# A change to a kernel

A Trainium2 kernel in raw Bass for eight cores. Each change is traced through the code before it is run; then its result is given, and at the end why.

## The inputs

The reference program's inputs, by name, type and shape, before any split over the cores:

~~~text
x: float32 [16, 128, 256]
ctx_2048: float32 [16, 128, 256]
mask_1x1x2048x2048_if1: int32 [1, 1, 256, 256]
mask_BxS2_bk0: bool [16, 128]
L0_attn_slope_rate: float32 [16, 1, 1]
L0_attn_w_qkv: float32 [6144, 256]
L0_attn_w_gate: float32 [2048, 256]
L0_attn_w_out: float32 [256, 2048]
L0_attn_norm_w: float32 [2048]
L0_xattn_wq: float32 [128, 128]
L0_xattn_bq: float32 [128]
L0_xattn_wk: float32 [128, 128]
L0_xattn_bk: float32 [128]
L0_xattn_wv: float32 [128, 128]
L0_xattn_bv: float32 [128]
L0_xattn_wo: float32 [128, 128]
L0_xattn_bo: float32 [128]
L0_ffn_gate_w: float32 [8, 256]
L0_ffn_shared_wg: float32 [352, 256]
L0_ffn_shared_wu: float32 [352, 256]
L0_ffn_shared_wd: float32 [256, 352]
L0_ffn_exp_wg: float32 [8, 176, 256]
L0_ffn_exp_wu: float32 [8, 176, 256]
L0_ffn_exp_wd: float32 [8, 256, 176]
L1_attn_Wq: float32 [256, 2048]
L1_attn_Wk: float32 [256, 1024]
L1_attn_Wv: float32 [256, 1024]
L1_attn_Wg: float32 [256, 8]
L1_attn_Wc: float32 [2048, 256]
L1_attn_bc: float32 [256]
L1_xattn_wq: float32 [256, 2048]
L1_xattn_wk: float32 [256, 512]
L1_xattn_wv: float32 [256, 512]
L1_xattn_wo: float32 [2048, 256]
L1_xattn_wk_ctx: float32 [256, 512]
L1_xattn_wv_ctx: float32 [256, 512]
L1_xattn_q_norm_w: float32 [128]
L1_xattn_k_norm_w: float32 [128]
L1_ffn_W_router: float32 [256, 8]
L1_ffn_W_gate: float32 [256, 688]
L1_ffn_W_up: float32 [256, 688]
L1_ffn_W_down: float32 [688, 256]
L1_ffn_sA_gate: float32 [256, 8]
L1_ffn_sB_gate: float32 [8, 688]
L1_ffn_sA_up: float32 [256, 8]
L1_ffn_sB_up: float32 [8, 688]
L1_ffn_sA_down: float32 [688, 8]
L1_ffn_sB_down: float32 [8, 256]
L1_ffn_A_gate: float32 [8, 256, 8]
L1_ffn_B_gate: float32 [8, 8, 688]
L1_ffn_A_up: float32 [8, 256, 8]
L1_ffn_B_up: float32 [8, 8, 688]
L1_ffn_A_down: float32 [8, 688, 8]
L1_ffn_B_down: float32 [8, 8, 256]
L1_ffn_expert_bias: float32 [8]
L2_attn_Wq: float32 [256, 32, 64]
L2_attn_bq: float32 [32, 64]
L2_attn_Wk: float32 [256, 8, 64]
L2_attn_bk: float32 [8, 64]
L2_attn_Wv: float32 [256, 8, 64]
L2_attn_bv: float32 [8, 64]
L2_attn_Wo: float32 [32, 64, 256]
L2_attn_bo: float32 [256]
L2_attn_sinks: float32 [32]
L2_ffn_A: float32 [8, 64, 256]
L2_ffn_Bw: float32 [8, 256, 64]
L2_ffn_Wg: float32 [8, 256]
L3_attn_Ws: float32 [256, 32]
L3_attn_Wa: float32 [256, 32]
L3_attn_Wo: float32 [256, 256]
L3_attn_bo: float32 [256]
L3_ffn_gate_w: float32 [16, 256]
L3_ffn_w1: float32 [16, 352, 256]
L3_ffn_w2: float32 [16, 256, 176]
L3_ffn_shared_w1: float32 [704, 256]
L3_ffn_shared_w2: float32 [256, 352]
~~~

## The kernel

This version passes the check below. Parts that the changes do not touch are left out, as marked.

~~~python
from contextlib import ExitStack
import concourse.bass as bass
import numpy as np
from concourse import mybir
F32 = mybir.dt.float32
F32R = mybir.dt.float32r
I32 = mybir.dt.int32
U8 = mybir.dt.uint8
ALU = mybir.AluOpType
ACT = mybir.ActivationFunctionType
AX = mybir.AxisListType.X
P = 128
B = 2
D = 256
KD = D // P
N = B * P
# ... lines 17 to 33 left out
class Core:
    def __init__(self, nc, ctx, dram):
# ... lines 36 to 41 left out
        self.bank = [ctx.enter_context(nc.psum_tensor(f"bank{i}", [P, 512], F32)) for i in range(8)]
        self.bank_n = [b[:, 0:N] for b in self.bank]
# ... lines 44 to 55 left out
        self.ident = self.constant("ident")
    def sb(self, name, shape, dt=F32, ctx=None):
        return (ctx or self.ctx).enter_context(self.nc.sbuf_tensor(name, shape, dt))
    def sem(self, name):
        self.sems_used += 1
        return self.shared_sems[self.sems_used - 1]
# ... lines 62 to 69 left out
    def weights(self, name):
        base = WEIGHT_BASE.get(name, 0)
        out = {}
        for part, lo, hi in WEIGHT_PARTS[name]:
            out[part] = self.arena[:, base + lo:base + hi]
        return out
    def load(self, eng, name):
# ... lines 77 to 79 left out
        if name == "L0a":
            first = width - HEAD_PAIRS * PAIR_SIZE + 6 * P
            pieces = [(self.first_loaded, first), (self.pair_loaded[0], PAIR_SIZE - 6 * P)]
            lo = 0
            for loaded, size in pieces + [(self.pair_loaded[r], PAIR_SIZE) for r in range(1, HEAD_PAIRS)]:
                eng.dma_start(self.arena[:, base + lo:base + lo + size], self.dram["w_L0a"][:, lo:lo + size]).then_inc(loaded, 16)
                lo += size
            return
        eng.dma_start(self.arena[:, base:base + width], self.dram[f"w_{name}"]).then_inc(self.weights_loaded[name], 16)
    def work(self, name):
        return self.carver(self.arena, *WORK[name])
    def exact_work(self):
        return self.carver(self.exact_parts, 0, EXACT_SIZE)
    def carver(self, area, lo, hi):
        taken = [lo]
        def carve(*shape):
            size = int(np.prod(shape))
            a = area[:, taken[0]:taken[0] + size]
            taken[0] += size
            assert taken[0] <= hi, (taken[0], hi)
            if len(shape) == 2:
                return a.rearrange("p (a b) -> p a b", a=shape[0])
            if len(shape) == 3:
# ... lines 103 to 114 stand in the diff
    return a.bitcast(F32R)
# ... lines 116 to 122 stand in the diff
        s["stats_done"], s["mv_done"], s["rstd_done"], s["xn_done"], s["turned"], s["features_done"])
    turned_bank = [core.bank[b][:, 0:D].rearrange("p (k t) -> p k t", k=KD) for b in range(B)]
    of_sequence = lambda a, b: a[:, :, b * P:(b + 1) * P]
    def vector(dve):
        nc.vector.memset(half, -0.5)
        dve.wait_ge(core.x_loaded, 16)
        nc.vector.bn_stats(stats[:, 0, :], core.x[:, 0, :]).then_inc(stats_done, 1)
        for b in range(B):
            dve.wait_ge(stats_done, b + 1)
            nc.vector.bn_aggr(mv[:, b, :], stats[:, b, :]).then_inc(mv_done, 1)
            if b + 1 < B:
                nc.vector.bn_stats(stats[:, b + 1, :], core.x[:, b + 1, :]).then_inc(stats_done, 1)
            dve.wait_ge(mv_done, b + 1)
            nc.vector.tensor_scalar(rstd[:, b:b + 1], mv[:, b, 1:2], LN_EPS, None, ALU.add).then_inc(s["eps_done"], 1)
        for b in range(B):
            dve.wait_ge(rstd_done, b + 1)
# ... lines 139 to 144 stand in the diff
                nc.vector.tensor_tensor(exact(of_sequence(s["xl"], b)), turned_bank[b], of_sequence(s["xh"], b),
                                        ALU.subtract).then_inc(features_done, 1)
    def gpsimd(pool):
        for b in range(B):
            pool.wait_ge(s["eps_done"], b + 1)
            nc.gpsimd.tensor_tensor(rstd[:, b:b + 1], rstd[:, b:b + 1], half[:, b:b + 1], ALU.pow).then_inc(rstd_done, 1)
    def tensor(pe):
        pe.wait_ge(core.const_loaded, 16)
        keep_clock(core)
        for b in range(B):
            pe.wait_ge(xn_done, b + 1)
            for k in range(KD):
                last = nc.tensor.transpose(turned_bank[b][:, k, :], xn[:, b, k * P:(k + 1) * P], core.ident)
            last.then_inc(turned, 1)
    def scalar(act):
        for b in range(B):
            act.wait_ge(turned, b + 1)
            if "xh" in s:
                nc.scalar.activation(exact(of_sequence(s["xh"], b)), turned_bank[b], ACT.Copy).then_inc(s["xh_done"], 1)
            else:
                nc.scalar.activation(core.xnT[:, :, b, :], turned_bank[b], ACT.Copy).then_inc(features_done, 1)
    return vector, gpsimd, tensor, scalar
def norm_state(core, name, carve, turn_to_features=True, exact_carve=None):
    names = ["stats_done", "mv_done", "eps_done", "rstd_done", "xn_done", "turned", "features_done"]
    s = {n: core.sem(f"{name}_{n}") for n in names + (["xh_done"] if exact_carve else [])}
# ... lines 170 to 177 left out
class SplitWeights:
    def __init__(self, core, name, weights, exact_carve):
        self.nc, self.weights, self.width = core.nc, weights, weights.shape[1] // KD
        self.high, self.low = exact_carve(KD * self.width), exact_carve(KD * self.width)
        self.high_done, self.done = core.sem(f"{name}_high_done"), core.sem(f"{name}_split_done")
    def split(self, dve):
        self.nc.vector.tensor_copy(exact(self.high), self.weights).then_inc(self.high_done, 1)
        dve.wait_ge(self.high_done, 1)
        self.nc.vector.tensor_tensor(exact(self.low), self.weights, self.high, ALU.subtract).then_inc(self.done, 1)
    def multiply(self, pe, out, s):
        pe.wait_ge(self.done, 1)
        columns = lambda part, k: exact(part[:, k * self.width:(k + 1) * self.width])
# ... lines 190 to 199 left out
                last = self.nc.tensor.matmul(out[:, b, :], exact(s["xl"])[:, k, b * P:(b + 1) * P], columns(self.high, k),
                                             start=False, stop=(k == KD - 1), skip_group_check=True)
        return last
def lightning_attention(core):
# ... lines 204 to 208 left out
    QKG, V = 3 * KD * P, KD * 2 * P
    AT = {"qkg0": (0, QKG), "v": (QKG, QKG + V), "qkg1": (QKG + V, 2 * QKG + V), "out": (2 * QKG + V, 2 * QKG + 2 * V)}
    SLOTS = 2
    block = core.sublayer()
    sem = lambda name: core.sem(f"L0a_{name}")
    carve, exact_carve = core.work("L0a"), core.exact_work()
    s = norm_state(core, "L0a", carve, exact_carve=exact_carve)
    xh, xl = exact(s["xh"]), exact(s["xl"])
    wh, wl = exact_carve(SLOTS, 2 * QKG + 2 * V), exact_carve(SLOTS, 2 * QKG + 2 * V)
# ... lines 218 to 223 left out
    q_bank, k_bank, _, g_bank, s_bank, o_bank = core.bank_n[0:6]
    v_bank, y_bank = core.bank[2][:, :], core.bank[6][:, :]
    def high(r, part):
        lo, hi = AT[part]
        return exact(wh[:, r % SLOTS, lo:hi])
    def low(r, part):
# ... lines 230 to 232 left out
    wh_done, wl_qkg_done, wl_vo_done = sem("wh_done"), sem("wl_qkg_done"), sem("wl_vo_done")
    q_made, k_made, v_made, g_made = sem("q_made"), sem("k_made"), sem("v_made"), sem("g_made")
# ... lines 235 to 238 left out
    ssq_made, msq_done, rms_done, y_made = sem("ssq_made"), sem("msq_done"), sem("rms_done"), sem("y_made")
    n_vector, n_gpsimd, n_tensor, n_scalar = normalise(core, s)
    over_tokens = lambda a: a.rearrange("p (b t) -> p b t", b=B)
    @block.gpsimd
    def _(pool):
        nc.gpsimd.memset(zeros, 0.0)
        n_gpsimd(pool)
        def rest(r, part):
            pool.wait_ge(wh_done, 4 * r + (2 if part == "v" else 4))
            lo, hi = AT[part]
            nc.gpsimd.tensor_tensor(low(r, part), pairs[:, r, lo:hi], wh[:, r % SLOTS, lo:hi],
                                    ALU.subtract).then_inc(wl_vo_done, 1)
# ... lines 251 to 284 left out
        for step in range(H + 2):
# ... lines 286 to 381 left out
        for step in range(H + 1):
# ... lines 383 to 415 left out
        def rest(h):
            lo, hi = AT[f"qkg{h % 2}"]
            dve.wait_ge(wh_done, 4 * (h // 2) + (1 if h % 2 == 0 else 3))
            nc.vector.tensor_tensor(low(h // 2, f"qkg{h % 2}"), pairs[:, h // 2, lo:hi], wh[:, h // 2 % SLOTS, lo:hi],
                                    ALU.subtract).then_inc(wl_qkg_done, 1)
# ... lines 421 to 449 left out
def channel_cross_attention(core):
# ... lines 451 to 453 left out
    SM, PT = 6, 12
# ... lines 455 to 458 left out
    SCALE = 1.0 / float(np.sqrt(np.float32(C)))
    w = core.weights("L0x")
    block = core.sublayer()
    sem = lambda name: core.sem(f"L0x_{name}")
    carve = core.work("L0x")
# ... lines 464 to 467 left out
    exact_carve = core.exact_work()
# ... lines 469 to 479 left out
    bank = core.bank
# ... lines 481 to 494 left out
    inverted, oT_done, y_made, y_added = sem("inverted"), sem("oT_done"), sem("y_made"), sem("y_added")
    n_vector, n_gpsimd, _, _ = normalise(core, s, tokens=q_all)
    both = lambda a: a.rearrange("p b d -> p (b d)")
# ... lines 498 to 522 left out
    def _(pe):
# ... lines 524 to 565 left out
        for step in range(made_at(SEQS - 1) + 6):
# ... lines 567 to 598 left out
            if step >= O_LAG and (step - O_LAG) % 2 == 0 and step <= made_at(SEQS - 1):
# ... lines 600 to 606 left out
                for kh in range(2):
                    for g in range(4):
                        left = v_one[:, m % 2, kh, 32 * g:32 * g + 32] if part == 0 else v_mask(n)
# ... lines 610 to 620 left out
    def _(act):
        act.wait_ge(core.weights_loaded["L0x"], 16)
        for i in range(B):
            act.wait_ge(proj_made, i + 1)
            bias = w["bk"] if i == 0 else w["bq"]
# ... lines 626 to 639 left out
        for step in range(UNITS + PT_LAG):
# ... lines 641 to 653 left out
            if step < UNITS:
# ... lines 655 to 658 left out
                for half in range(2):
                    last = nc.scalar.activation(probs[:, u % SM, half * D:(half + 1) * D],
                                                sm[:, u % SM, half * D:(half + 1) * D], ACT.Exp,
                                                bias=peak_neg[:, u % SM, half:half + 1], scale=-1.0)
                last.then_inc(exp_done, 1)
    @block.vector
    def _(dve):
# ... lines 666 to 687 left out
        for j in range(B // 2):
            dve.wait_ge(v_made, j + 1)
            nc.vector.tensor_tensor(v_all[:, 2 * j:2 * j + 2, :].rearrange("p b (h c) -> p (b h) c", h=2),
                                    t_bank[1][:, :].rearrange("p (a c) -> p a c", a=4), bv, ALU.add).then_inc(v_done, 1)
# ... lines 692 to 699 left out
        def add_to_x(i):
            dve.wait_ge(y_made, i + 1)
            xb = core.x[:, i, :]
            nc.vector.scalar_tensor_tensor(out=xb, in0=o_bank[i][:, 0:D], scalar=w["bo"], in1=xb,
                                           op0=ALU.add, op1=ALU.add).then_inc(y_added if i < SEQS - 1 else core.sublayer_done, 1)
        for step in range(made_at(SEQS - 1) + 8):
# ... lines 706 to 711 left out
            if 1 <= step <= UNITS:
                u = step - 1
                dve.wait_ge(masked, u + 1)
                for half in range(2):
                    part = sm[:, u % SM, half * D:(half + 1) * D]
                    last = nc.vector.tensor_tensor_reduce(out=part, in0=part, in1=fill[:, half * D:(half + 1) * D],
                                                          scale=1.0, scalar=3e38, op0=ALU.add, op1=ALU.min,
                                                          accum_out=peak_neg[:, u % SM, half:half + 1])
                last.then_inc(peak_done, 1)
            for i in range(SEQS):
                if step in (made_at(i) + 1, made_at(i) + 2):
                    invert_sums(i, step - made_at(i) - 1)
                if step == made_at(i) + 3:
                    normalise_heads(i)
                if step == made_at(i) + 7:
# ... lines 727 to 738 stand in the diff
        sem("logits_made"), sem("scored"), sem("route_step"), sem("share_done"), sem("share_turned"), sem("shareT_done"))
    logits = logits_bank[:, 0:B * E].rearrange("p (b e) -> p b e", b=B)
    gate_split = SplitWeights(core, name, gate, exact_carve)
    def logits_tensor(pe):
        gate_split.multiply(pe, logits, s).then_inc(logits_made, 1)
# ... lines 744 to 751 stand in the diff
            act.wait_ge(logits_made, 1)
            nc.scalar.activation(score, logits, ACT.Sigmoid).then_inc(scored, 1)
        else:
            act.wait_ge(step_done, 3)
# ... lines 756 to 762 stand in the diff
            done[0] += 1
# ... lines 764 to 810 stand in the diff
        step(nc.vector.tensor_copy(exact(share_parts[:, :, 0:R]), share))
        nc.vector.tensor_tensor(exact(share_parts[:, :, R:2 * R]), share, share_parts[:, :, 0:R],
                                ALU.subtract).then_inc(share_done, 1)
    return shareT, shareT_done, gate_split, (vector, logits_tensor, share_tensor, score_scalar, share_scalar)
# ... lines 815 to 845 stand in the diff
            core.load(sp, what)
# ... lines 847 to 890 stand in the diff
                out = y_bank[:, j * D:(j + 1) * D]
                nc.tensor.matmul(out, exact(hh[:, i % 2, tokens]), high, start=(i == 0 and j == 0), stop=False,
                                 skip_group_check=True)
# ... lines 894 to 905 stand in the diff
            if i == 0:
                act.wait_ge(core.weights_loaded[name], 16)
# ... lines 908 to 980 stand in the diff
    experts(core, "L0f", 8, 2, "sigmoid", 14, 11, scale=2.5, floor=1e-20)
def experts_2(core):
    experts(core, "L2f", 8, 1, "softmax", 4, 4, gated=False, scale=4.0)
def experts_3(core):
    experts(core, "L3f", 16, 6, "softmax", 25, 22)
LOADS = {"L0f": ["L1a"], "L1x": ["L1f"], "L1f": ["L2a"], "L2a": ["L2f", "L3a"], "L2x": ["L3f"], "L2f": [], "L3a": [],
         "L3x": ["L3sel"], "L3f": []}
def power_attention(core):
    nc, HQ, HK, OFFSET, EPS = core.nc, 16, 8, 6.906768, 1e-6
    SCALE = 1.0 / 128 ** 0.5
    w = core.weights("L1a")
# ... lines 992 to 995 left out
    C_SLOTS = 3
    block = core.sublayer()
    sem = lambda n: core.sem(f"L1a_{n}")
    carve, exact_carve = core.work("L1a"), core.exact_work()
    s = norm_state(core, "L1a", carve, exact_carve=exact_carve)
    xh, xl = exact(s["xh"]), exact(s["xl"])
# ... lines 1002 to 1011 left out
    on_bank, y_bank, v_bank = core.bank[4:6], (core.bank[2][:, :], core.bank[6][:, :]), core.bank[7][:, :]
# ... lines 1013 to 1015 left out
    causalT, ones = core.constant("causalT"), core.constant("ones")
    over_t = lambda m: m.unsqueeze(1).to_broadcast([P, B, P])
    by_token = lambda m: m.rearrange("p (j t) -> p j t", j=B)
    g_made, gate_step, exp0_done, soft_done, log_done, cum_made, cum_done = (
        sem("g_made"), sem("gate_step"), sem("exp0_done"), sem("soft_done"), sem("log_done"), sem("cum_made"), sem("cum_done"))
# ... lines 1021 to 1028 left out
    zh_done, zl_done, y_made, x_step = sem("zh_done"), sem("zl_done"), sem("y_made"), sem("x_step")
    n_vector, n_gpsimd, n_tensor, n_scalar = normalise(core, s)
# ... lines 1031 to 1051 left out
        for step in range(HQ + 2):
# ... lines 1053 to 1060 left out
    def _(pe):
# ... lines 1062 to 1074 left out
        for step in range(HQ + 4):
# ... lines 1076 to 1105 left out
            if step < HQ and step % 4 == 1:
# ... lines 1107 to 1111 left out
                high, low = (exact(part[:, r % 2, :]).rearrange("p (k n) -> p k n", k=KD) for part in (v_high, v_low))
# ... lines 1113 to 1170 left out
        nc.scalar.activation(soft, soft, ACT.Ln, bias=1.0).then_inc(soft_done, 1)
        round_v(0)
        for step in range(HQ + 2):
# ... lines 1174 to 1247 left out
        for step in range(HQ + 4):
# ... lines 1249 to 1303 left out
    sem = lambda n: core.sem(f"L1x_{n}")
    carve = core.work("L1x")
# ... lines 1306 to 1310 left out
    sums = carve(2, 24)
    qT, kT, v = carve(2, 16, P), carve(2, 4, 2 * P), carve(2, 2, 512)
    sm, probs, pT, oT = s["xn"].rearrange("p (a b) d -> p a (b d)", a=2), carve(2, 512), carve(2, 512), carve(2, 256)
    peak, peak_neg, total = carve(2, 2), carve(2, 2), carve(2, 2)
# ... lines 1315 to 1317 left out
    p_bank, x_bank, s_bank, t_bank, o_bank, y_bank = (
        core.bank[0:2], core.bank[2], core.bank[3], core.bank[4], core.bank[5], core.bank[6:8])
# ... lines 1320 to 1328 left out
    p_turned, pT_done, o_made, oT_done, y_made = (
        sem("p_turned"), sem("pT_done"), sem("o_made"), sem("oT_done"), sem("y_made"))
    n_vector, n_gpsimd, n_tensor, n_scalar = normalise(core, s)
# ... lines 1332 to 1340 left out
        for step in range(LEAD + NU):
# ... lines 1342 to 1378 left out
        for step in range(STEPS):
# ... lines 1380 to 1447 left out
        for step in range(LEAD + NU + LAG_O):
# ... lines 1449 to 1502 left out
        for step in range(LEAD + NU):
# ... lines 1504 to 1557 left out
def sink_attention(core):
# ... lines 1559 to 1571 left out
    SM = 3
    block = core.sublayer()
    sem = lambda n: core.sem(f"L2a_{n}")
    carve = core.work("L2a")
# ... lines 1576 to 1580 left out
    peak, sinks, sink_part, total = carve(2, 8), carve(32), carve(2, 8), carve(2, 8)
    p_bank, x_bank, s_bank, t_bank, o_bank, y_bank = (
        core.bank[0], core.bank[1], core.bank[2:4], core.bank[4:6], core.bank[6], core.bank[7])
# ... lines 1584 to 1590 left out
    p_turned, pT_done, o_made, oT_done, y_made, y_read, bias_added = (
        sem("p_turned"), sem("pT_done"), sem("o_made"), sem("oT_done"), sem("y_made"), sem("y_read"), sem("bias_added"))
    n_vector, n_gpsimd, n_tensor, n_scalar = normalise(core, s)
# ... lines 1594 to 1601 left out
        for step in range(STEPS):
# ... lines 1603 to 1620 left out
        for step in range(STEPS):
# ... lines 1622 to 1688 left out
        for step in range(STEPS):
# ... lines 1690 to 1713 left out
    def _(dve):
# ... lines 1715 to 1733 left out
        for step in range(STEPS):
            if step < NP:
# ... lines 1736 to 1739 left out
                else:
                    r = ROPES.index(n)
                    bias = w["bk"] if kind == "k" else w["bq"][:, 512 * int(kind[1]):512 * int(kind[1]) + 512]
# ... lines 1743 to 1777 left out
            if step == SLOT[3]:
                dve.wait_ge(s["xn_done"], B)
                nc.vector.tensor_tensor(core.x[:, :, :], core.x[:, :, :], w["bo"].unsqueeze(1).to_broadcast([P, B, D]), ALU.add).then_inc(bias_added, 1)
# ... lines 1781 to 1783 left out
def lora_experts(core):
    nc, CH, R = core.nc, 6, 72
    w = core.weights("L1f")
    IN, DOWN = 2 * KD * P, D + R
    W, SLOTS, ROUTES = IN + DOWN, 4, 9
    chunk_w = w["chunks"].rearrange("p (c f) -> p c f", c=CH)
    block = core.sublayer()
    sem = lambda n: core.sem(f"L1f_{n}")
    carve, exact_carve = core.work("L1f"), core.exact_work()
    s = norm_state(core, "L1f", carve, exact_carve=exact_carve)
    xh, xl = exact(s["xh"]), exact(s["xl"])
# ... lines 1795 to 1801 stand in the diff
    factor, low_gate, low_up, low_down = (carve(N)[0:R, :] for _ in range(4))
    silu, h = carve(2, N), carve(2, N)
    g_bank, u_bank, y_bank = core.bank_n[0:2], core.bank_n[2:4], core.bank[6]
    a_bank, b_bank, factor_bank = (core.bank_n[n][0:R, :] for n in (4, 5, 6))
    select_done, wh_done, wl_done, ah_done, al_done = (
        sem("select_done"), sem("wh_done"), sem("wl_done"), sem("ah_done"), sem("al_done"))
    low_made, factor_made, chunk_down, low_down_made = sem("low_made"), sem("factor_made"), sem("chunk_down"), sem("low_down_made")
    factor_done, low_done, low_down_done = sem("factor_done"), sem("low_done"), sem("low_down_done")
    g_made, u_made, silu_done, h_done = sem("g_made"), sem("u_made"), sem("silu_done"), sem("h_done")
    hh_done, hl_done, y_made = sem("hh_done"), sem("hl_done"), sem("y_made")
    n_vector, n_gpsimd, n_tensor, n_scalar = normalise(core, s)
    @block.sync
    def _(sp):
        for what in LOADS["L1f"]:
            core.load(sp, what)
    @block.gpsimd
    def _(pool):
        n_gpsimd(pool)
        def rest(c):
            pool.wait_ge(wh_done, c + 1)
            nc.gpsimd.tensor_tensor(exact(wl[:, c % SLOTS, :]), chunk_w[:, c, :], wh[:, c % SLOTS, :], ALU.subtract).then_inc(wl_done, 1)
        rest(0)
        pool.wait_ge(ah_done, 1)
        nc.gpsimd.tensor_tensor(exact(al), w["a_in"], ah, ALU.subtract).then_inc(al_done, 1)
# ... lines 1826 to 1828 left out
    def _(pe):
        def three_passes(bank, high, low, stop, width=P):
# ... lines 1831 to 1837 left out
        def wide(c):
            if c >= 2:
                pe.wait_ge(h_done, c - 1)
            pe.wait_ge(wl_done, c + 1)
# ... lines 1842 to 1844 left out
        def low_rank(c):
            columns = slice(c * P, (c + 1) * P)
            nc.tensor.matmul(g_bank[c % 2], w["b_gate"][0:R, columns], low_gate, start=False, stop=True).then_inc(g_made, 1)
            nc.tensor.matmul(u_bank[c % 2], w["b_up"][0:R, columns], low_up, start=False, stop=True).then_inc(u_made, 1)
        def down(c):
            pe.wait_ge(hh_done, c + 1)
            pe.wait_ge(hl_done, c + 1)
            high, low = exact(wh[:, c % SLOTS, IN:W]), exact(wl[:, c % SLOTS, IN:W])
            h_high, h_low = exact(hh[:, c % 2, :]), exact(hl[:, c % 2, :])
            nc.tensor.matmul(a_bank, high[:, D:DOWN], h_high, start=(c == 0), stop=False)
            nc.tensor.matmul(a_bank, low[:, D:DOWN], h_high, start=False, stop=False)
            last = nc.tensor.matmul(a_bank, high[:, D:DOWN], h_low, start=False, stop=(c == CH - 1))
            if c == CH - 1:
                last.then_inc(low_down_made, 1)
            for j in range(B):
                tokens, out = slice(j * P, (j + 1) * P), y_bank[:, j * D:(j + 1) * D]
                nc.tensor.matmul(out, h_high[:, tokens], high[:, 0:D], start=(c == 0 and j == 0), stop=False, skip_group_check=True)
                nc.tensor.matmul(out, h_high[:, tokens], low[:, 0:D], start=False, stop=False, skip_group_check=True)
                last = nc.tensor.matmul(out, h_low[:, tokens], high[:, 0:D], start=False, stop=False, skip_group_check=True)
            last.then_inc(chunk_down, 1)
        n_tensor(pe)
        logits_tensor(pe)
        wide(0)
        pe.wait_ge(al_done, 1)
        for bank, at in ((a_bank, 0), (b_bank, KD * R)):
            last = three_passes(bank, exact(ah[:, at:at + KD * R]), exact(al[:, at:at + KD * R]), stop=True, width=R)
        last.then_inc(low_made, 1)
        wide(1)
# ... lines 1873 to 1879 stand in the diff
                low_rank(c)
            if 1 <= c < CH - 1:
                wide(c + 1)
            if c >= 1:
                down(c - 1)
        pe.wait_ge(low_down_done, 1)
        for j in range(B):
            last = nc.tensor.matmul(y_bank[:, j * D:(j + 1) * D], low_down[:, j * P:(j + 1) * P],
                                    w["b_down"][0:R, :], start=False, stop=True, skip_group_check=True)
        last.then_inc(y_made, 1)
    @block.scalar
    def _(act):
        def round_chunk(c):
            if c >= SLOTS:
                act.wait_ge(chunk_down, c - SLOTS + 1)
            nc.scalar.activation(exact(wh[:, c % SLOTS, :]), chunk_w[:, c, :], ACT.Copy).then_inc(wh_done, 1)
        act.wait_ge(core.weights_loaded["L1f"], 16)
        round_chunk(0)
# ... lines 1898 to 1904 stand in the diff
        act.wait_ge(factor_made, 1)
        nc.scalar.copy(factor, factor_bank).then_inc(factor_done, 1)
        for c in range(CH + 1):
            if c < CH:
                act.wait_ge(g_made, c + 1)
                if c >= 2:
                    act.wait_ge(h_done, c - 1)
                nc.scalar.activation(silu[:, c % 2, :], g_bank[c % 2], ACT.Silu).then_inc(silu_done, 1)
            if c >= 1:
                act.wait_ge(h_done, c)
                if c >= 3:
                    act.wait_ge(chunk_down, c - 2)
                nc.scalar.activation(exact(hh[:, (c - 1) % 2, :]), h[:, (c - 1) % 2, :], ACT.Copy).then_inc(hh_done, 1)
# ... lines 1918 to 1920 left out
    def _(dve):
        dve.wait_ge(core.weights_loaded["L1f"], 16)
        gate_split.split(dve)
        n_vector(dve)
        for _ in r_vector(dve):
# ... lines 1926 to 1930 left out
        for c in range(CH + 1):
            if c < CH:
                dve.wait_ge(silu_done, c + 1)
                dve.wait_ge(u_made, c + 1)
                if c >= 2:
                    dve.wait_ge(hl_done, c - 1)
                nc.vector.tensor_tensor(h[:, c % 2, :], u_bank[c % 2], silu[:, c % 2, :], ALU.mult).then_inc(h_done, 1)
            if c >= 1:
                dve.wait_ge(hh_done, c)
# ... lines 1940 to 1947 left out
def token_attention(core, name):
    nc = core.nc
    own = name == "L3a"
    SCALE = 1.0 / float(np.sqrt(32)) if own else 1.0 / 16
    w = core.weights(name)
    block = core.sublayer()
    sem = lambda n: core.sem(f"{name}_{n}")
    carve = core.work(name)
    s = norm_state(core, name, carve)
    sm, pT = carve(B, P), carve(B, P)
    peak, total = carve(B), carve(B)
    s_bank, v_bank, t_bank, y_bank = core.bank[0:2], core.bank[2:4], core.bank[4:6], core.bank[6:8]
# ... lines 1960 to 1968 left out
    inverted, p_done, p_turned, pT_done, y_made, b_added = (
        sem("inverted"), sem("p_done"), sem("p_turned"), sem("pT_done"), sem("y_made"), sem("b_added"))
    n_vector, n_gpsimd, n_tensor, n_scalar = normalise(core, s)
# ... lines 1972 to 2079 left out
def column_cross_attention(core):
    nc = core.nc
    SCALE = 1.0 / 16
    block = core.sublayer()
    sem = lambda n: core.sem(f"L3x_{n}")
    carve = core.work("L3x")
# ... lines 2086 to 2088 left out
    peak, total = carve(B, 2), carve(B, 2)
    s_bank, y_bank = core.bank[2:4], core.bank[4:6]
    scores_made, peak_done, peak_negated, exp_done = sem("scores_made"), sem("peak_done"), sem("peak_negated"), sem("exp_done")
    inverted, p_done, y_made = sem("inverted"), sem("p_done"), sem("y_made")
    n_vector, n_gpsimd, _, _ = normalise(core, s, tokens=xn)
# ... lines 2094 to 2216 left out
def arrays_of(i):
    T = np.transpose
# ... lines 2219 to 2236 left out
    hidden = lambda e, sh, f: rows(wide(np.concatenate([T(e.reshape(-1, D)), T(sh)], 1), f)).reshape(P, KD, -1, P)
    down = lambda e, sh: rows(np.concatenate([e.transpose(0, 2, 1).reshape(-1, D), T(sh)], 0)).reshape(P, -1, D)
# ... lines 2239 to 2281 left out
    rank = lambda a, sh: np.concatenate([a.transpose(1, 0, 2).reshape(a.shape[1], -1), sh], 1)
# ... lines 2283 to 2301 left out
        core = Core(nc, ctx, dram)
# ... lines 2303 to 2310 left out
        for first, end in zip(PARTS, (*PARTS[1:], len(core.sublayers))):
# ... lines 2312 to 2345 left out
    shared = arrays_of(inputs)
# ... lines 2347 to 2356 left out
~~~

## The check

Each version is built for the chip and then run in the instruction-level simulator with its race detector on. The run must end, and the outputs must be finite and agree with the reference within bounds. A version can fail by a data race, a semaphore race, a deadlock, NaN or inf, wrong values, a read of memory that it has not written, or a refusal by the build. The simulator fills memory that was never written with NaN and refuses most reads of bytes that still belong to an earlier tile.

## Change 1, to the kernel above

~~~diff
--- before.py
+++ after.py
@@ -103,12 +103,12 @@
                 return a.rearrange("p (a b c) -> p a b c", a=shape[0], b=shape[1])
             return a
         return carve
-ARENA = 37212
+ARENA = 37167
 WORK = {"L0a": (0, 9000), "L0x": (0, 22300), "L0f": (0, 9000), "L1a": (0, 9000), "L1x": (0, 17250), "L1f": (24500, ARENA),
         "L2a": (17200, 33690), "L2x": (0, 4600), "L2f": (0, 4600), "L3a": (0, 4600), "L3x": (0, 4600), "L3f": (0, 4600)}
-WEIGHT_BASE = {"L0a": 9000, "L0x": 34521, "L0f": 22300, "L1a": 9000, "L1x": 24500, "L1f": 17250, "L2a": 3600,
+WEIGHT_BASE = {"L0a": 9000, "L0x": 34476, "L0f": 22300, "L1a": 9000, "L1x": 24500, "L1f": 17250, "L2a": 3600,
                "L2f": 33690, "L3a": 36270, "L3f": 4600, "L3sel": 24000}
-EXACT_SIZE = 12288
+EXACT_SIZE = 12352
 HEAD_PAIRS = 8
 PAIR_SIZE = 10 * D
 def exact(a):
@@ -116,7 +116,7 @@
 def keep_clock(core):
     for _ in range(WARM):
         core.nc.tensor.matmul(core.bank[1][:, D:D + P], core.ident, core.ident, start=True, stop=True)
-def normalise(core, s, tokens=None):
+def normalise(core, s, tokens=None, before_low=None):
     nc = core.nc
     mv, rstd, half, xn, stats = s["mv"], s["rstd"], s["half"], s["xn"], s["stats"]
     stats_done, mv_done, rstd_done, xn_done, turned, features_done = (
@@ -139,6 +139,8 @@
             out = xn[:, b, :] if tokens is None else tokens[:, b, :]
             nc.vector.tensor_scalar(out, core.x[:, b, :], mv[:, b, 0:1], rstd[:, b:b + 1],
                                     ALU.subtract, ALU.mult).then_inc(xn_done, 1)
+        if before_low is not None:
+            before_low(dve)
         if "xl" in s:
             for b in range(B):
                 dve.wait_ge(s["xh_done"], b + 1)
@@ -727,12 +729,13 @@
                     add_to_x(i)
 def router(core, name, E, top, kind, s, gate, carve, exact_carve, bias=None, scale=1.0, floor=0.0, ones=0):
     nc = core.nc
+    R, KEPT = E + ones, E + 8 - top
+    BLANK, TAKEN = -2e38, -3e38
     logits_bank, turn_bank = core.bank[7][:, 0:N], core.bank[7][:, N:2 * N]
-    R = E + ones
-    score, chosen_by, rank, total = carve(B, E), carve(B, E), carve(B, E), carve(B)
-    share = carve(B, R)
-    share_parts, shareT = exact_carve(B, 2 * R), exact_carve(N)
-    ahead = carve(B * E * (E + 1))
+    of_psum = lambda at, n: core.bank[7][:, at:at + B * n].rearrange("p (b n) -> p b n", b=B)
+    score, left, kept, share, sums = of_psum(32, E), of_psum(64, KEPT), of_psum(112, E), of_psum(144, R), core.bank[7][:, 178:178 + B]
+    listed, best, total = carve(B, KEPT), carve(B, 8), carve(B)
+    share_parts, shareT = exact_carve(B, P), exact_carve(N)
     assert kind == "sigmoid" or scale == 2.0 ** round(np.log2(scale))
     sem = lambda n: core.sem(f"{name}_{n}")
     logits_made, scored, step_done, share_done, share_turned, shareT_done = (
@@ -744,8 +747,7 @@
     def share_tensor(pe):
         pe.wait_ge(share_done, 1)
         for b in range(B):
-            last = nc.tensor.matmul(turn_bank[0:2 * R, b * P:(b + 1) * P], share_parts[:, b, :], core.ident,
-                                    start=True, stop=True)
+            last = nc.tensor.transpose(turn_bank[:, b * P:(b + 1) * P], share_parts[:, b, :], core.ident)
         last.then_inc(share_turned, 1)
     def score_scalar(act):
         if kind == "sigmoid":
@@ -756,7 +758,7 @@
             nc.scalar.activation(score, score, ACT.Exp).then_inc(scored, 1)
     def share_scalar(act):
         act.wait_ge(share_turned, 1)
-        nc.scalar.copy(exact(shareT[0:2 * R, :]), turn_bank[0:2 * R, :]).then_inc(shareT_done, 1)
+        nc.scalar.copy(exact(shareT[:, :]), turn_bank).then_inc(shareT_done, 1)
     def vector(dve):
         done = [0]
         def step(instruction):
@@ -764,47 +766,47 @@
             instruction.then_inc(step_done, 1)
             dve.wait_ge(step_done, done[0])
         each = lambda a: a.unsqueeze(2).to_broadcast([P, B, E])
-        step(nc.vector.memset(ahead, 0.0))
+        nc.vector.memset(listed[:, :, E:KEPT], BLANK)
+        step(nc.vector.memset(share_parts, 0.0))
         if kind == "softmax":
             dve.wait_ge(logits_made, 1)
             step(nc.vector.tensor_reduce(total, logits, AX, ALU.max))
             step(nc.vector.tensor_tensor(score, logits, each(total), ALU.subtract))
             dve.wait_ge(scored, 1)
-            step(nc.vector.tensor_reduce(total, score, AX, ALU.add))
-            step(nc.vector.reciprocal(total, total))
-            step(nc.vector.scalar_tensor_tensor(out=score, in0=score, scalar=scale, in1=each(total), op0=ALU.mult, op1=ALU.mult))
-        dve.wait_ge(scored, 1)
-        by = score
-        if bias is not None:
-            step(nc.vector.tensor_tensor(chosen_by, score, bias.unsqueeze(1).to_broadcast([P, B, E]), ALU.add))
-            by = chosen_by
+            step(nc.vector.tensor_reduce(sums, score, AX, ALU.add))
+            step(nc.vector.reciprocal(total, sums))
+            step(nc.vector.scalar_tensor_tensor(out=listed[:, :, 0:E], in0=score, scalar=scale, in1=each(total),
+                                                op0=ALU.mult, op1=ALU.mult))
+        else:
+            dve.wait_ge(scored, 1)
+            if bias is not None:
+                step(nc.vector.tensor_tensor(listed[:, :, 0:E], score, bias.unsqueeze(1).to_broadcast([P, B, E]), ALU.add))
+            else:
+                step(nc.vector.tensor_copy(listed[:, :, 0:E], score))
         yield
-        h = E // 2
-        while h:
-            lower, upper = (by.rearrange("p b (k n) -> p (b k) n", n=2 * h)[:, :, at:at + h] for at in (0, h))
-            blocks = ahead.rearrange("p (m r) -> p m r", r=2 * h * (E + 1))
-            against = lambda rows, columns: blocks[:, :, rows * E:(rows + h) * E].rearrange(
-                "p m (i f) -> p m i f", f=E)[:, :, :, columns:columns + h]
-            shape = [P, B * E // (2 * h), h, h]
-            along_rows = lambda v: v.unsqueeze(3).to_broadcast(shape)
-            along_columns = lambda v: v.unsqueeze(2).to_broadcast(shape)
-            nc.vector.tensor_tensor(against(h, 0), along_columns(lower), along_rows(upper), ALU.is_ge)
-            last = nc.vector.tensor_tensor(against(0, h), along_columns(upper), along_rows(lower), ALU.is_gt)
-            h //= 2
+        for b in range(B):
+            last = nc.vector.max(best[:, b, :], listed[:, b, 0:E])
         step(last)
-        step(nc.vector.tensor_reduce(rank, ahead.rearrange("p (b r) -> p b r", b=B)[:, :, 0:E * E].rearrange(
-            "p b (e f) -> p b e f", f=E), AX, ALU.add))
+        step(nc.vector.memset(best[:, :, top:8], BLANK))
+        for b in range(B):
+            last = nc.vector.match_replace(left[:, b, :], best[:, b, :], listed[:, b, :], TAKEN)
+        step(last)
         yield
         if kind == "sigmoid":
-            step(nc.vector.scalar_tensor_tensor(out=score, in0=rank, scalar=float(top), in1=score, op0=ALU.is_lt, op1=ALU.mult))
-            step(nc.vector.tensor_reduce(total, score, AX, ALU.add))
-            step(nc.vector.tensor_scalar(total, total, floor, None, ALU.add))
-            step(nc.vector.reciprocal(total, total))
-            last = nc.vector.scalar_tensor_tensor(out=share[:, :, 0:E], in0=score, scalar=scale, in1=each(total),
+            value = listed[:, :, 0:E]
+            if bias is not None:
+                value = carve(B, E)
+                step(nc.vector.tensor_copy(value, score))
+            step(nc.vector.scalar_tensor_tensor(out=kept, in0=left[:, :, 0:E], scalar=TAKEN, in1=value,
+                                                op0=ALU.is_equal, op1=ALU.mult))
+            step(nc.vector.tensor_reduce(sums, kept, AX, ALU.add))
+            step(nc.vector.tensor_scalar(sums, sums, floor, None, ALU.add))
+            step(nc.vector.reciprocal(total, sums))
+            last = nc.vector.scalar_tensor_tensor(out=share[:, :, 0:E], in0=kept, scalar=scale, in1=each(total),
                                                   op0=ALU.mult, op1=ALU.mult)
         else:
-            last = nc.vector.scalar_tensor_tensor(out=share[:, :, 0:E], in0=rank, scalar=float(top), in1=score,
-                                                  op0=ALU.is_lt, op1=ALU.mult)
+            last = nc.vector.scalar_tensor_tensor(out=share[:, :, 0:E], in0=left[:, :, 0:E], scalar=TAKEN,
+                                                  in1=listed[:, :, 0:E], op0=ALU.is_equal, op1=ALU.mult)
         if ones:
             last = nc.vector.memset(share[:, :, E:R], scale)
         step(last)
@@ -815,31 +817,39 @@
 def experts(core, name, E, top, kind, chunks, routed, gated=True, **how):
     nc = core.nc
     w = core.weights(name)
-    PARTS_IN = 2 * KD if gated else KD
-    IN = PARTS_IN * P
+    GATES = 2 if gated else 1
+    IN = GATES * KD * P
     W = IN + D
     chunk_w = w["chunks"].rearrange("p (c f) -> p c f", c=chunks)
-    select_loaded = (w["select"] if "select" in w else core.weights("L3sel")["select"])[0:2 * E, :]
+    select_loaded = w["select"] if "select" in w else core.weights("L3sel")["select"]
     order = list(range(routed, chunks)) + list(range(routed))
     shared = chunks - routed
     SLOTS, LOW_SLOTS, LAG = 5, 4, 2
+    DEEP = 2 if gated else 4
+    assert shared or chunks <= DEEP
     block = core.sublayer()
     sem = lambda n: core.sem(f"{name}_{n}")
     carve, exact_carve = core.work(name), core.exact_work()
     s = norm_state(core, name, carve, exact_carve=exact_carve)
     xh, xl = exact(s["xh"]), exact(s["xl"])
     wh, wl = exact_carve(SLOTS, W), exact_carve(LOW_SLOTS, W)
-    select = exact(exact_carve(routed * P)[0:2 * E, :])
-    first, partly, h = (carve(2, N) for _ in range(3))
+    select = exact(exact_carve(routed * P))
+    first, partly = carve(DEEP, N), carve(2, N)
     hh, hl = exact_carve(2, N), exact_carve(2, N)
     shareT, shareT_done, gate_split, (r_vector, logits_tensor, share_tensor, score_scalar, share_scalar) = router(
         core, name, E, top, kind, s, w["router"], carve, exact_carve, **how)
-    g_bank, u_bank, c_bank, y_bank = core.bank_n[0:2], core.bank_n[2:4], core.bank_n[4:6], core.bank[6]
-    wh_done, wl_in_done, wl_down_done, select_done = sem("wh_done"), sem("wl_in_done"), sem("wl_down_done"), sem("select_done")
+    g_bank, u_bank, c_bank, y_bank = core.bank_n[0:DEEP], core.bank_n[2:4], core.bank_n[4:6], core.bank[6]
+    h = [core.bank[4 + n][:, N:2 * N] for n in range(2)]
+    wh_done, wl_done, select_done = sem("wh_done"), sem("wl_done"), sem("select_done")
     g_made, u_made, c_made, down_made = sem("g_made"), sem("u_made"), sem("c_made"), sem("down_made")
     first_done, partly_done, h_done = sem("first_done"), sem("partly_done"), sem("h_done")
     hh_done, hl_done, y_made = sem("hh_done"), sem("hl_done"), sem("y_made")
-    n_vector, n_gpsimd, n_tensor, n_scalar = normalise(core, s)
+    n_vector, n_gpsimd, n_tensor, n_scalar = normalise(core, s, before_low=gate_split.split)
+    def first_read(eng, i):
+        if not gated or i < shared:
+            eng.wait_ge(h_done, i + 1)
+        else:
+            eng.wait_ge(partly_done, i - shared + 1)
     @block.sync
     def _(sp):
         for what in LOADS[name]:
@@ -847,44 +857,56 @@
     @block.gpsimd
     def _(pool):
         n_gpsimd(pool)
+        pool.wait_ge(s["xn_done"], B)
         for i, c in enumerate(order):
             pool.wait_ge(wh_done, i + 1)
             if i >= LOW_SLOTS:
                 pool.wait_ge(down_made, i - LOW_SLOTS + 1)
-            nc.gpsimd.tensor_tensor(exact(wl[:, i % LOW_SLOTS, 0:IN]), chunk_w[:, c, 0:IN], wh[:, i % SLOTS, 0:IN],
-                                    ALU.subtract).then_inc(wl_in_done, 1)
+            nc.gpsimd.tensor_tensor(exact(wl[:, i % LOW_SLOTS, :]), chunk_w[:, c, :], wh[:, i % SLOTS, :],
+                                    ALU.subtract).then_inc(wl_done, 1)
     @block.tensor
     def _(pe):
         n_tensor(pe)
-        pe.wait_ge(s["features_done"], B)
         logits_tensor(pe)
-        def hidden(i, c):
+        def hidden(i):
+            high = exact(wh[:, i % SLOTS, 0:IN]).rearrange("p (j m) -> p j m", m=P)
+            low = exact(wl[:, i % LOW_SLOTS, 0:IN]).rearrange("p (j m) -> p j m", m=P)
+            banks = (g_bank[i % DEEP], u_bank[i % 2])
+            def high_passes(n):
+                if n == 0 and i >= DEEP:
+                    pe.wait_ge(first_done, i - DEEP + 1)
+                if n == 1 and i >= 2:
+                    first_read(pe, i - 2)
+                for k in range(KD):
+                    nc.tensor.matmul(banks[n], high[:, n * KD + k, :], xh[:, k, :], start=(k == 0), stop=False)
+                    nc.tensor.matmul(banks[n], high[:, n * KD + k, :], xl[:, k, :], start=False, stop=False)
+            def low_passes(n):
+                pe.wait_ge(wl_done, i + 1)
+                for k in range(KD):
+                    last = nc.tensor.matmul(banks[n], low[:, n * KD + k, :], xh[:, k, :], start=False, stop=(k == KD - 1))
+                last.then_inc((g_made, u_made)[n], 1)
+            pe.wait_ge(wh_done, i + 1)
+            high_passes(0)
+            if i > 0:
+                low_passes(0)
+            if gated:
+                high_passes(1)
+            if i == 0:
+                low_passes(0)
+            if gated:
+                low_passes(1)
+        def choose(i):
+            c = order[i]
+            if c == 0:
+                pe.wait_ge(shareT_done, 1)
+                pe.wait_ge(select_done, 1)
             if i >= 2:
                 pe.wait_ge(h_done, i - 1)
-            high = exact(wh[:, i % SLOTS, 0:IN]).rearrange("p (j m) -> p j m", m=P)
-            low = exact(wl[:, i % LOW_SLOTS, 0:IN]).rearrange("p (j m) -> p j m", m=P)
-            pe.wait_ge(wh_done, i + 1)
-            for j in range(PARTS_IN):
-                bank = (g_bank, u_bank)[j // KD][i % 2]
-                nc.tensor.matmul(bank, high[:, j, :], xh[:, j % KD, :], start=(j % KD == 0), stop=False)
-                nc.tensor.matmul(bank, high[:, j, :], xl[:, j % KD, :], start=False, stop=False)
-            pe.wait_ge(wl_in_done, i + 1)
-            for j in range(PARTS_IN):
-                bank = (g_bank, u_bank)[j // KD][i % 2]
-                last = nc.tensor.matmul(bank, low[:, j, :], xh[:, j % KD, :], start=False, stop=(j % KD == KD - 1))
-                if j % KD == KD - 1:
-                    last.then_inc((g_made, u_made)[j // KD], 1)
-            if c < routed:
-                if c == 0:
-                    share_tensor(pe)
-                    pe.wait_ge(shareT_done, 1)
-                    pe.wait_ge(select_done, 1)
-                nc.tensor.matmul(c_bank[i % 2], select[:, c * P:(c + 1) * P], exact(shareT[0:2 * E, :]),
-                                 start=True, stop=True).then_inc(c_made, 1)
+            nc.tensor.matmul(c_bank[i % 2], select[:, c * P:(c + 1) * P], exact(shareT[:, :]),
+                             start=True, stop=True).then_inc(c_made, 1)
         def down(i):
             pe.wait_ge(hh_done, i + 1)
             pe.wait_ge(hl_done, i + 1)
-            pe.wait_ge(wl_down_done, i + 1)
             high, low = exact(wh[:, i % SLOTS, IN:W]), exact(wl[:, i % LOW_SLOTS, IN:W])
             for j in range(B):
                 tokens = slice(j * P, (j + 1) * P)
@@ -894,12 +916,29 @@
                 nc.tensor.matmul(out, exact(hh[:, i % 2, tokens]), low, start=False, stop=False, skip_group_check=True)
                 last = nc.tensor.matmul(out, exact(hl[:, i % 2, tokens]), high, start=False, stop=(i == chunks - 1),
                                         skip_group_check=True)
-            last.then_inc(down_made if i < chunks - 1 else y_made, 1)
-        for step in range(chunks + LAG):
-            if step < chunks:
-                hidden(step, order[step])
-            if step >= LAG:
-                down(step - LAG)
+                if i == chunks - 1:
+                    last.then_inc(y_made, 1)
+            if i < chunks - 1:
+                last.then_inc(down_made, 1)
+        if shared:
+            for step in range(chunks + LAG):
+                if step == shared:
+                    share_tensor(pe)
+                if step < chunks:
+                    hidden(step)
+                    if step >= shared:
+                        choose(step)
+                if step >= LAG:
+                    down(step - LAG)
+        else:
+            for i in range(chunks):
+                hidden(i)
+            share_tensor(pe)
+            for step in range(chunks + 1):
+                if step < chunks:
+                    choose(step)
+                if step >= 1:
+                    down(step - 1)
     @block.scalar
     def _(act):
         def split(i):
@@ -908,73 +947,85 @@
             if i >= SLOTS:
                 act.wait_ge(down_made, i - SLOTS + 1)
             nc.scalar.activation(exact(wh[:, i % SLOTS, :]), chunk_w[:, order[i], :], ACT.Copy).then_inc(wh_done, 1)
+        def take_first(i):
+            act.wait_ge(g_made, i + 1)
+            if i >= DEEP:
+                first_read(act, i - DEEP)
+            nc.scalar.activation(first[:, i % DEEP, :], g_bank[i % DEEP], ACT.Silu if gated else ACT.Copy).then_inc(first_done, 1)
+        def round_h(i):
+            act.wait_ge(h_done, i + 1)
+            if i >= 2:
+                act.wait_ge(down_made, i - 1)
+            nc.scalar.activation(exact(hh[:, i % 2, :]), h[i % 2], ACT.Copy).then_inc(hh_done, 1)
         split(0)
         if "select" not in w:
             act.wait_ge(core.weights_loaded["L3sel"], 16)
         nc.scalar.activation(select, select_loaded, ACT.Copy).then_inc(select_done, 1)
         n_scalar(act)
+        split(1)
         score_scalar(act)
-        split(1)
-        for step in range(chunks + 1):
-            if step == shared:
-                share_scalar(act)
-            if step < chunks:
-                act.wait_ge(g_made, step + 1)
-                if step >= 2:
-                    act.wait_ge(h_done, step - 1)
-                nc.scalar.activation(first[:, step % 2, :], g_bank[step % 2],
-                                     ACT.Silu if gated else ACT.Copy).then_inc(first_done, 1)
-            if step + 2 < chunks:
-                split(step + 2)
-            if step >= 1:
-                i = step - 1
-                act.wait_ge(h_done, i + 1)
+        if shared:
+            for step in range(chunks + 1):
+                if step >= 1:
+                    round_h(step - 1)
+                if step == shared:
+                    share_scalar(act)
+                if step < chunks:
+                    take_first(step)
+                if step + 2 < chunks:
+                    split(step + 2)
+        else:
+            for i in range(chunks):
                 if i >= 2:
-                    act.wait_ge(down_made, i - 1)
-                nc.scalar.activation(exact(hh[:, i % 2, :]), h[:, i % 2, :], ACT.Copy).then_inc(hh_done, 1)
+                    split(i)
+                take_first(i)
+            share_scalar(act)
+            for i in range(chunks):
+                round_h(i)
     @block.vector
     def _(dve):
         dve.wait_ge(core.weights_loaded[name], 16)
-        gate_split.split(dve)
         n_vector(dve)
-        def hidden(i, c):
-            dve.wait_ge(first_done, i + 1)
+        def hidden(i):
+            c = order[i]
             if i >= 2:
                 dve.wait_ge(hl_done, i - 1)
-            source = first
+            dve.wait_ge(first_done, i + 1)
             if gated:
                 dve.wait_ge(u_made, i + 1)
-                out = partly if c < routed else h
-                last = nc.vector.tensor_tensor(out[:, i % 2, :], u_bank[i % 2], first[:, i % 2, :], ALU.mult)
-                source = partly
-            if c < routed:
-                dve.wait_ge(c_made, c + 1)
-                if gated:
-                    last.then_inc(partly_done, 1)
-                    dve.wait_ge(partly_done, c + 1)
-                last = nc.vector.tensor_tensor(h[:, i % 2, :], c_bank[i % 2], source[:, i % 2, :], ALU.mult)
-            last.then_inc(h_done, 1)
-        def rests(i):
-            dve.wait_ge(wh_done, i + 1)
-            if i >= LOW_SLOTS:
-                dve.wait_ge(down_made, i - LOW_SLOTS + 1)
-            nc.vector.tensor_tensor(exact(wl[:, i % LOW_SLOTS, IN:W]), chunk_w[:, order[i], IN:W], wh[:, i % SLOTS, IN:W],
-                                    ALU.subtract).then_inc(wl_down_done, 1)
+            if c >= routed:
+                nc.vector.tensor_tensor(h[i % 2], u_bank[i % 2], first[:, i % 2, :], ALU.mult).then_inc(h_done, 1)
+                return
+            source = first[:, i % DEEP, :]
+            if gated:
+                source = partly[:, i % 2, :]
+                nc.vector.tensor_tensor(source, u_bank[i % 2], first[:, i % 2, :], ALU.mult).then_inc(partly_done, 1)
+                dve.wait_ge(partly_done, c + 1)
+            dve.wait_ge(c_made, c + 1)
+            nc.vector.tensor_tensor(h[i % 2], c_bank[i % 2], source, ALU.mult).then_inc(h_done, 1)
+        def rest(i):
             dve.wait_ge(hh_done, i + 1)
-            nc.vector.tensor_tensor(exact(hl[:, i % 2, :]), h[:, i % 2, :], hh[:, i % 2, :], ALU.subtract).then_inc(hl_done, 1)
+            if i >= 2:
+                dve.wait_ge(down_made, i - 1)
+            nc.vector.tensor_tensor(exact(hl[:, i % 2, :]), h[i % 2], hh[:, i % 2, :], ALU.subtract).then_inc(hl_done, 1)
         routing = r_vector(dve)
-        for i, c in enumerate(order):
+        if not shared:
+            for _ in routing:
+                pass
+        for i in range(chunks):
             if i < shared:
                 next(routing, None)
-            elif i == shared:
+            if shared and i >= 1:
+                rest(i - 1)
+            if i == shared:
                 for _ in routing:
                     pass
-            hidden(i, c)
-            if i >= 1:
-                rests(i - 1)
-        rests(chunks - 1)
-        dve.wait_ge(y_made, 1)
+            hidden(i)
+            if not shared and i >= 1:
+                rest(i - 1)
+        rest(chunks - 1)
         for j in range(B):
+            dve.wait_ge(y_made, j + 1)
             last = nc.vector.tensor_tensor(core.x[:, j, :], y_bank[:, j * D:(j + 1) * D], core.x[:, j, :], ALU.add)
         last.then_inc(core.sublayer_done, 1)
 def experts_0(core):
@@ -1795,7 +1846,7 @@
     wh, wl = exact_carve(SLOTS, W), exact_carve(SLOTS, W)
     ah, al = exact_carve(2 * KD * R), exact_carve(2 * KD * R)
     hh, hl = exact_carve(2, N), exact_carve(2, N)
-    select = exact(exact_carve(R)[0:2 * ROUTES, :])
+    select = exact(exact_carve(R))
     shareT, shareT_done, gate_split, (r_vector, logits_tensor, share_tensor, score_scalar, share_scalar) = router(
         core, "L1f", 8, 2, "sigmoid", s, w["router"], carve, exact_carve, bias=w["bias"], scale=0.125,
         floor=1e-8, ones=1)
@@ -1873,7 +1924,7 @@
         share_tensor(pe)
         pe.wait_ge(select_done, 1)
         pe.wait_ge(shareT_done, 1)
-        nc.tensor.matmul(factor_bank, select, exact(shareT[0:2 * ROUTES, :]), start=True, stop=True).then_inc(factor_made, 1)
+        nc.tensor.matmul(factor_bank, select, exact(shareT[:, :]), start=True, stop=True).then_inc(factor_made, 1)
         pe.wait_ge(low_done, 1)
         for c in range(CH + 1):
             if c < CH:
@@ -1898,7 +1949,7 @@
         nc.scalar.activation(exact(ah), w["a_in"], ACT.Copy).then_inc(ah_done, 1)
         n_scalar(act)
         score_scalar(act)
-        nc.scalar.activation(select, w["select"][0:2 * ROUTES, :], ACT.Copy).then_inc(select_done, 1)
+        nc.scalar.activation(select, w["select"], ACT.Copy).then_inc(select_done, 1)
         for c in range(1, SLOTS):
             round_chunk(c)
         share_scalar(act)
~~~

### Trace

1. Diff in order.
 - Constants: `ARENA` 37167, L0x weight base 34476, `EXACT_SIZE` 12352.
 - `normalise`: new `before_low` hook on VectorE.
 - Router: score, left, kept, share and sums move to bank 7; ranking becomes `max` plus `match_replace`; `share_parts` is padded to 128 columns; transposes replace matmuls.
 - Experts: `select` and `shareT` span 128 partitions; `DEEP` first buffers and banks; `h` moves to banks 4 and 5, columns 256:512, beside `c_bank`; one `wl_done`; new `first_read` waits; new PE, ACT and DVE loops; `y_made` per j.
 - L1f: full-height `select` and `shareT`.

2. Space. L0f weights are 14·768 + 16 + 11·128 = 12176, and 22300 + 12176 = 34476, exactly the new L0x base. L0x keeps 37167 − 34476 = 2691 words, as before (37212 − 34521). Exact area for L3f: xh, xl 1024; wh 3840; wl 3072; select 2816; hh, hl 1024; share_parts 256; shareT 256; split 64. The sum is 12352, equal to the limit. The two areas together grow by 64 − 45 = 19 words, 76 bytes per partition; the full SBUF total cannot be formed. L1f loses 45 words of work, but its router falls from 212 words to 28 + 16 + 2 + 16 = 62.

3. Bank 7 ranges for E=16, top=6: logits 0:32, score 32:64, left 64:100, kept 112:144, share 144:176, sums 178:180, turned 256:512. For E=8, top=1, left ends at 94; for L1f, share ends at 162. No overlap.

4. Does any VectorE instruction take two PSUM tensors? The Trainium skill's PSUM page says the second is read as zeros. `kept` takes `left` (PSUM) with `value`, which is `listed` or a carved copy of `score`; the copy exists for this. The share line takes `kept` with SBUF `total`; softmax takes `left` with `listed`; the low part takes `share` with `share_parts`. In `rest`, `h` is paired with `hh`. One PSUM input each, and every output is fp32.

5. Ranking. `max` gives eight values from E ≥ 8. `best[:, :, top:8]` becomes BLANK, 8 − top of them, and `listed` holds exactly KEPT − E = 8 − top BLANK entries. So `match_replace` consumes the padding with the blanks and marks `top` entries TAKEN. `step` separates each stage. The unsignalled `listed` memset precedes a signalled memset on VectorE's FIFO queue, and the `step` wait follows.

6. Padding. `step(nc.vector.memset(share_parts, 0.0))` writes all 256 columns before the 2R are filled, so transposed rows from 2R up are zero. `select` rows above 2E come from a DMA to all partitions, `self.arena[:, ...]`. They are written; their values are left out, and multiply zeros.

7. Removed `features_done` wait before `logits_tensor`: do the logits read xl early? L1f calls `n_tensor(pe); logits_tensor(pe)` with no such wait and passes, so the wait should sit in `multiply`, whose middle is left out. `gate_split.split` now runs before the xl subtraction, and `multiply` still waits on `self.done`. Softmax still reaches step 3 after memset, reduce and subtract, matching `act.wait_ge(step_done, 3)`.

8. Deadlock, shared path (3 shared). At PE step 3, `share_tensor` needs `share_done`. DVE finishes the routing in its i=2 trip, needing only logits and score. ACT at step 3 does `round_h(2)`, which needs h(2) and `down_made` ≥ 1; down(0) was issued at PE step 2. Then come `share_scalar` and `take_first(3)`. Middle trip i=8: split(8) at ACT step 6 needs down(3), PE step 5; Pool 8 needs down(4), PE step 6; hidden(8) needs first(6) and partly(6). All lie earlier. Last trip: down(13) needs hh and hl of 13, produced by `round_h(13)` and `rest(13)`. No cycle.

9. L2f, four chunks: no slot recurs in wh, wl, first or the g banks. choose(2) waits `h_done` 1 and follows down(0), issued at step 1. `rest(0)` follows hidden(1), which needs c(1), issued before down(0). It progresses.

10. Byte reuse. DVE rewrites `h[i % 2]` after `wait_ge(hl_done, i - 1)`, which covers both readers of h(i−2). `first` is rewritten after `first_read(act, i - DEEP)`; `u_bank` after `first_read(pe, i - 2)`. `partly_done` counts i − shared + 1, matching `order`. `hl` is rewritten after `down_made` i − 1. Byte ranges are safe.

11. Bank sharing of `h` and `c_bank`. PE's choose(i) writes bank 4 + i%2 and waits only `h_done` ≥ i − 1. In L2f, down(i−2) precedes it and orders both h readers. In the shared path choose(i) precedes down(i−2). choose(3) is covered: shareT_done follows round_h(2), which follows h(2), which follows rest(1). For choose(4): hidden(4) waits first(2), h(2), wh and wl; the last PE down is down(1). `rest(2)` on DVE reads bank 4, columns 256:512, and none of these waits covers it. So PE may write bank 4 while DVE reads its other half. In time, hidden(4) usually leaves room; the order is still missing.

12. `y_bank` is one bank, 6. In the last down, j=0 ends with `last.then_inc(y_made, 1)`, then PE issues three matmuls into columns 256:512 of the same bank. DVE does `dve.wait_ge(y_made, j + 1)`; at value 1 it reads columns 0:256 of bank 6. Does anything hold this read until PE's j=1 matmuls end? The only further wait, `y_made` ≥ 2, comes after the j=0 add is issued. The old code had one wait after both halves. The skill's PSUM page counts a TensorE write with a VectorE read of one bank and quadrant as a collision even at disjoint columns, and both operands span all four quadrants. This occurs at the end of every experts sublayer, first in L0f.

13. Weighing. Arithmetic, space, routing and slot waits close. Two bank-level orderings are missing: c against h (possible on some schedules) and the y halves (PE writes and DVE reads released to run together). The bytes never overlap, so a detector working only on bytes would let it pass; that is the main uncertainty. The forecast is an unordered PSUM bank access, most plainly at `y_bank`.

Verdict before the run: it fails with a data race (chance of passing: 42 in 100).

### Result

The version failed with a data race.

~~~text
PsumBankConflict: PSUM bank conflict (core 0): PE WRITE(bank4) and the earlier DVE READ(bank4) both use PSUM bank 4, partitions 0-31, and nothing orders them: the earlier instruction is DVE instruction #315 and engine PE is only synchronized with DVE instructions through #314.
Prior Instruction I-3121 : DVE TensorTensor wait:S[shared97]>=1 out=[dt.float32r@exact_parts_set+9856:[[12352, 128], [1, 256]]] in=[dt.float32@bank4_set+256:[[512, 128], [1, 256]], dt.float32@exact_parts_set+9344:[[12352, 128], [1, 256]]] op=AluOpType.subtract  update:S[shared102]++1
Current Instruction I-1669 :  PE Matmult wait:S[shared100]>=3 out=[dt.float32@bank4_set:[[512, 128], [1, 256]]] in=[dt.float32r@exact_parts_set+10624:[[12352, 128], [1, 256]], dt.float32r@exact_parts_set+8064:[[12352, 128], [1, 128]]] start_tensor_calc=True stop_tensor_calc=True tile_size=(128, 128) tile_position=(0, 0)  update:S[shared96]++1
~~~

## Trying a fix

Step 11 found this fault: PE's Matmult, waiting shared100 (`h_done`) ≥ 3, is `choose(4)` writing bank 4; DVE #315 is `rest(2)` reading `h`. `hl_done` ≥ i − 1 must replace that wait. Step 12's `y_bank` overlap is the same slip; there both halves must finish first.

~~~diff
--- before.py
+++ after.py
@@ -902,5 +902,5 @@
                 pe.wait_ge(select_done, 1)
             if i >= 2:
-                pe.wait_ge(h_done, i - 1)
+                pe.wait_ge(hl_done, i - 1)
             nc.tensor.matmul(c_bank[i % 2], select[:, c * P:(c + 1) * P], exact(shareT[:, :]),
                              start=True, stop=True).then_inc(c_made, 1)
@@ -1026,5 +1026,5 @@
         rest(chunks - 1)
         for j in range(B):
-            dve.wait_ge(y_made, j + 1)
+            dve.wait_ge(y_made, B)
             last = nc.vector.tensor_tensor(core.x[:, j, :], y_bank[:, j * D:(j + 1) * D], core.x[:, j, :], ALU.add)
         last.then_inc(core.sublayer_done, 1)
~~~

`hl_done` ≥ i − 1 follows `rest(i - 2)`, itself after the rounding to `hh` and the `c_bank` read. The new risk is a deadlock: `rest(i - 2)` needs at most `down(i - 4)`, issued earlier, and in L2f no down. `y_made` reaches B with the last matmul. No space changes. A fault in the left-out lines or wrong values could still be hidden. Chance of passing: 85 in 100.

The patched version passed the check.

The run confirms that with both waits in place no fault is left that the check reports; the patched version was not run on a chip. The patch cures the fault. `pe.wait_ge(hl_done, i - 1)` adds only the missing order. `dve.wait_ge(y_made, B)` gives up the overlap of the first half's add with the last matmuls, which the change had set up. No run tested that hunk alone, so its need rests on the code and the bank rule.

## Why change 1 failed

The deciding rule, from the message and the Trainium skill's PSUM page, is that two engines are kept apart by bank and 32-partition quadrant, not by bytes; here every operand spans all four quadrants. In the kernel before the change `h` was carved from SBUF, so banks 4 and 5 held only c in their use here, and `h_done` covered their reader. Moving `h` into them added two readers that `h_done` does not cover: `round_h` on ScalarE and, after it, `rest` on VectorE.

For `y_bank` the same rule applies. Before the change one increment after both halves, and one wait before both adds, kept the engines apart.

By that page, such accesses overlapping in time raise `PSUM_COLLISION` and can return wrong data on the chip even at disjoint columns. Whether they overlap there is not run.

The trace in hindsight. The forecast was right. Step 11 decided it: it named the reported pair. Step 13 put its weight on the other of the two faults, "most plainly at `y_bank`": the report is bank 4, whose `choose(4)` comes earlier in L0f than the last `down`. Its "possible on some schedules" holds only for an overlap in time; the order is missing on every schedule, since no wait supplies it. Step 11's "usually leaves room" was a guess.

Step 4's "every output is fp32" holds for the outputs in PSUM; `exact` makes some SBUF outputs float32r, as the message shows for `rest`. The result settles the doubt about a byte-only detector: this one counts banks. Step 12's `y_bank` fault is real by the code, but no run reported it. The patched version lacks it, since both adds wait until `y_made` has its two increments.

To carry over. When a buffer moves from SBUF into the unused half of a PSUM bank, recheck each wait before the other half's TensorE write. Together with the waits that PE has already passed, it must cover every earlier read or write by another engine in the same bank and quadrants, not only those in its own columns.
